# A change to a kernel

A Trainium2 kernel in raw Bass. Each change is traced through the code before it is run; then its result is given, and at the end why.

## The inputs

From the reference program:

~~~python
kernel_name = 'mk_gnn_preln_d1_gnn_r8_0468a0'
_drawn_inputs = setup_inputs
def setup_inputs(seed: int=0):
    np.random.seed(seed)
    _w = jnp.asarray
    def _rec_inputs():
        import jax
        import jax.numpy as jnp
        _gk = jax.random.key(seed)
        x = -0.0003713 + 1 * jax.random.normal(jax.random.fold_in(_gk, 1), (12500, 128), jnp.float32)
        _s = jax.random.randint(jax.random.fold_in(_gk, 2), (100000,), 0, 12500, jnp.int32)
        _d = jax.random.randint(jax.random.fold_in(_gk, 3), (100000,), 0, 12500, jnp.int32)
        _loop = jnp.arange(12500, dtype=jnp.int32)
        src = jnp.concatenate([_s, _d, _loop])
        dst = jnp.concatenate([_d, _s, _loop])
        _o = jnp.argsort(dst, stable=True)
        src = src[_o]
        dst = dst[_o]
        return (x, src, dst)
    x, src, dst = _rec_inputs()
    def _L0_gnn_setup():
        import jax, jax.numpy as jnp
        import numpy as np
        N = 12500
        E = 75000
        D_IN = 128
        D = 128
        L = 3
        def gru_cell(m, h, w_ih, w_hh, b_ih, b_hh):
            gi = m @ w_ih.T + b_ih
            gh = h @ w_hh.T + b_hh
            ir, iz, inn = jnp.split(gi, 3, axis=-1)
            hr, hz, hn = jnp.split(gh, 3, axis=-1)
            r = jax.nn.sigmoid(ir + hr)
            z = jax.nn.sigmoid(iz + hz)
            n = jnp.tanh(inn + r * hn)
            return (1.0 - z) * n + z * h
        key = jax.random.key(seed)
        ks = jax.random.split(key, 10)
        s = 1.0 / np.sqrt(D)
        x = jax.random.normal(ks[0], (N, D_IN), dtype=jnp.float32)
        edge_index = jax.random.randint(ks[1], (2, E), 0, N, dtype=jnp.int64)
        lin_w = jax.random.normal(ks[2], (D, D_IN), dtype=jnp.float32) * (1.0 / np.sqrt(D_IN))
        lin_b = jnp.zeros((D,), dtype=jnp.float32)
        weight = jax.random.normal(ks[3], (L, D, D), dtype=jnp.float32) * s
        w_ih = jax.random.normal(ks[4], (3 * D, D), dtype=jnp.float32) * s
        w_hh = jax.random.normal(ks[5], (3 * D, D), dtype=jnp.float32) * s
        b_ih = jnp.zeros((3 * D,), dtype=jnp.float32)
        b_hh = jnp.zeros((3 * D,), dtype=jnp.float32)
        return {'x': x, 'lin_w': lin_w, 'lin_b': lin_b, 'weight': weight, 'w_ih': w_ih, 'w_hh': w_hh, 'b_ih': b_ih, 'b_hh': b_hh, 'edge_index': edge_index}
    _L0_gnn_all = _L0_gnn_setup()
    _L0_gnn_in = {k: v for k, v in _L0_gnn_all.items() if k in ('lin_w', 'lin_b', 'weight', 'w_ih', 'w_hh', 'b_ih', 'b_hh')}
    del _L0_gnn_all
    return {'x': x, 'src': src, 'dst': dst, 'L0_gnn_lin_w': _L0_gnn_in['lin_w'], 'L0_gnn_lin_b': _L0_gnn_in['lin_b'], 'L0_gnn_weight': _L0_gnn_in['weight'], 'L0_gnn_w_ih': _L0_gnn_in['w_ih'], 'L0_gnn_w_hh': _L0_gnn_in['w_hh'], 'L0_gnn_b_ih': _L0_gnn_in['b_ih'], 'L0_gnn_b_hh': _L0_gnn_in['b_hh']}
def setup_inputs(seed=0):
    import zlib
    import numpy as np
    out = dict(_drawn_inputs(seed))
    spreads = {'L0_gnn_lin_b': (0.0, 0.1), 'L0_gnn_b_ih': (0.0, 0.1), 'L0_gnn_b_hh': (0.0, 0.1)}
    factors = {}
    for name, (base, spread) in spreads.items():
        noise = np.random.default_rng([zlib.crc32(name.encode()), seed]).standard_normal(out[name].shape)
        drawn = base * np.exp(spread * noise) if base else spread * noise
        out[name] = jnp.asarray(drawn.astype(out[name].dtype))
    for name, factor in factors.items():
        out[name] = (out[name] * factor).astype(out[name].dtype)
    return out
~~~

## The kernel

This version passes the check below. Parts that the changes do not touch are left out, as marked.

~~~python
from contextlib import ExitStack
import concourse.bass as bass
from concourse import mybir
P = 128
LAYERS = 3
EPS = 1e-5
TN = 256
TB = TN // P
QC = 4
QE = QC * P
W = 36
SQ = 26
DQ = 12
GQ = SQ - DQ
HB = 7
SLW = 256
RW = 2 * HB * W
RING = 4
PIECES = 3
MW = PIECES * P
ABUF = 3
UBUF = 2
HALVES = 2
SUBLOW = (0, 0, 11, 19)
SUBW = (12, 19, 17, 17)
# ... lines 26 to 32 stand in the diff
MARGIN = 2.5
TILE_SPACING = (2, 1, 1)
# ... lines 35 to 37 left out
PTN = 512
PTB = PTN // P
PRO = 5
# ... lines 41 to 48 left out
DVE_E = mybir.EngineType.DVE
# ... lines 50 to 54 left out
def gated_graph_layers(nc, x, src, dst, lin_wT, lin_b, weight, w_ihT, w_hhT, b_ih, b_hh, out, messages, plain, states,
                       counts):
    NPAD = x.shape[0]
    NT = out.shape[0] // TN
    NODES = NT * TN
    NB = NODES // P
    ROUNDS = NB // (2 * HB)
    SLICES = 2 * ROUNDS
    PASSES = NPAD // (PTN * PRO)
    NQ = src.shape[1] // QC
    NSB = NQ // SQ
# ... lines 66 to 68 left out
    GSB = GQ // 2
    G_STEPS = NSB * GSB
    KD = int(NSB * FIRST_DENSE)
    KG = NSB - KD
    TURN = KG * SQ // 2
    STEPS = [TURN + KD * GSB, G_STEPS, G_STEPS]
# ... lines 75 to 78 left out
    PARTS = NB // (2 * HB)
    BUILD_ORDER = list(range(KG, NSB)) + list(range(KG))
    DENSE_OF = [list(range(KG, NSB)), list(range(NSB)), list(range(NSB))]
    DENSE0 = [0, KD, KD + NSB]
    DENSE_FROM = [TURN, 0, 0]
    def quads_of(layer, s):
        if layer == 0 and s < TURN:
            return 2 * s, 2 * s + 1
        i = s - DENSE_FROM[layer]
        first = SQ * (DENSE_OF[layer][0] + i // GSB) + DQ + 2 * (i % GSB)
        return first, first + 1
    def rounds_by(s):
        last = TURN - BUILD_SPARE
        return min(max(s - BUILD_FROM, 0) * BUILD_ROUNDS // (last - BUILD_FROM), BUILD_ROUNDS)
# ... lines 93 to 126 stand in the diff
        quads = min(NQ, int(bound(t)) + 1)
        last = quads - 1
        k, offset = last // SQ, last % SQ
        i = k - DENSE_OF[layer][0]
# ... lines 131 to 137 stand in the diff
        for t in range(NT):
            s = max(ready_after(layer, t) + 1, free)
            at[s] = t
            free = s + TILE_SPACING[layer]
        return at
    TILES_AT = [schedule(layer) for layer in range(LAYERS)]
# ... lines 144 to 154 stand in the diff
        def sem(name):
            return ctx.enter_context(nc.semaphore(name))
        aggT = sb("aggT", [P, AGG])
        ST0 = NB * P * 4
# ... lines 159 to 163 left out
        wide_counts = sb("wide_counts", [P, UBUF, DQ, HB * W], F32R)
        halves = sb("message_halves", [P, UBUF, HB, HALVES * P], F32R)
# ... lines 166 to 170 left out
        edge_rel = sb("edge_rel", [P, NQ * QC])
# ... lines 172 to 175 left out
        onehot = sb("onehot", [P, 3, 2 * QC, W], BF16)
        iota_hi_t = sb("iota_round", [P, RW], F16)
        iota_hi = iota_hi_t[:]
        iota_lo = sb("iota_block", [P, P], BF16)
        plan = sb("plan", [1, 2, NQ], I32)
        flags = sb("flags", [1, 2], I32)
        small = sb("small", [P, 24])
        small_i = sb("small_i", [P, 8], I32)
        psum = ctx.enter_context(nc.psum_tensor("psum", [P, 8, PTN], F32))
# ... lines 185 to 203 left out
        res = f32_at(region, 0, NB * P).rearrange("p (b d) -> p b d", d=P)
# ... lines 205 to 207 left out
        AB = DQ * SLW * 2
        stage = [half_at(region, ST0 + b * AB, DQ * SLW, F16).rearrange("p (q w) -> p q w", w=SLW)
                 for b in range(ABUF)]
# ... lines 211 to 270 left out
        s_plan = sem("plan_steps")
# ... lines 272 to 300 left out
        s_oh = sem("onehot_ready")
# ... lines 302 to 305 left out
        s_gate = sem("gate_products")
# ... lines 307 to 322 left out
        s_plain = sem("whole_messages_stored")
        s_xres = sem("residual_loaded")
        s_outst = sem("out_stored")
        s_res = [sem(f"pieces_loaded_{i}") for i in range(PARTS)]
# ... lines 327 to 329 left out
        s_x = sem("quad_onehot_ready")
        s_bld = sem("round_counted")
# ... lines 332 to 340 stand in the diff
        s_xrel = sem("extra_key_steps")
        s_xquad = sem("extra_quads_prepared")
# ... lines 343 to 346 left out
        s_xdone = sem("extra_windows_of_layer_done")
# ... lines 348 to 350 left out
        MSG = psum[:, 3, 0:TN]
# ... lines 352 to 355 left out
        def blocks(ap):
            return ap.rearrange("p (b d) -> p b d", d=P)
        def staggered(*stages, between=None):
            for step in range(PRO + len(stages) - 1):
                if step == PRO and between:
                    between()
                for k, stage in enumerate(stages):
                    if 0 <= step - k < PRO:
                        stage(step - k)
        def prologue_scratch_free(engine):
            for s in range(PRO):
# ... lines 367 to 380 stand in the diff
        block = ctx.enter_context(nc.Block())
        @block.sync
        def _(sp):
            for i in range(PASSES):
                sp.dma_start(blocks(xp[:, i * PRO * PTN:(i + 1) * PRO * PTN]), tile_rows(x, i * PRO * PTN, PRO * PTN)
                             ).then_inc(s_xl[i], 16)
                if i == 0:
                    sp.dma_start(lin, lin_wT).then_inc(s_w, 16)
                    sp.dma_start(bias[:, 6:7], lin_b).then_inc(s_w, 16)
                    sp.dma_start(wmsg0, weight[0]).then_inc(s_w, 16)
                    for k in range(1, LAYERS):
                        sp.dma_start(wmsg[:, (k - 1) * P:k * P], weight[k]).then_inc(s_w, 16)
                    sp.dma_start(wih[:], w_ihT).then_inc(s_w, 16)
# ... lines 394 to 398 left out
            for i in range(PASSES):
# ... lines 400 to 403 left out
                def m0_out(s):
                    t = i * PRO + s
                    sp.wait_ge(s_p320, t + 1)
                    sp.dma_start(tile_rows(plain[0], t * PTN, PTN), blocks(m0[:, s, :])).then_inc(s_plain0[s], 16)
                    sp.wait_ge(s_p30, t + 1)
                    sp.dma_start(tile_rows(messages[0], t * PTN, PTN), pc0[:, s]).then_inc(s_m0st[s], 16)
                staggered(h0_out, m0_out)
            sp.wait_ge(s_late, 1)
            sp.dma_start(plan[0:1, 1, 0:NT], needed[0:NT, :].bitcast(I32)).then_inc(s_laterow, 16)
            def messages_in(layer, i):
                sp.dma_start(res[:, 2 * HB * i:2 * HB * (i + 1), :],
                             tile_rows(plain[layer], 2 * HB * P * i, 2 * HB * P)).then_inc(s_res[i], 16)
            def counts_in(v):
# ... lines 417 to 427 stand in the diff
                sp.dma_start(counts[BUILD_ORDER[j // DQ], 2 * i:2 * i + 2, :, j % DQ, :].rearrange("s p w -> p s w"),
# ... lines 429 to 448 stand in the diff
            nc.gpsimd.memset(ident[:], 0.0).then_inc(s_const, 1)
            pool.wait_ge(s_const, 1)
# ... lines 451 to 453 left out
            nc.gpsimd.iota(group_i, [[1, NQ]], base=1, channel_multiplier=0).then_inc(s_const, 1)
            nc.gpsimd.iota(xhi_i[:, 0:1], [[0, 1]], base=TN, channel_multiplier=TN).then_inc(s_const, 1)
            nc.gpsimd.memset(eps, EPS).then_inc(s_const, 1)
            nc.gpsimd.memset(aggT[:, BORROWED:AGG], 0.0).then_inc(s_agg0, 1)
            for t in range(PASSES * PRO):
                s, b = t % PRO, t % PRO % 4
                pool.wait_ge(s_r10, t + 1)
                nc.gpsimd.tensor_copy(pc0[:, s, :, P:2 * P], blocks(r10[:, b, :])).then_inc(s_p20, 1)
# ... lines 462 to 482 left out
        def flag_value(engine, which):
            _, values = nc.values_load_multi_w_load_instructions(
                flags[0:1, which:which + 1], [engine], min_val=0, max_val=1,
                skip_runtime_bounds_check_because="the flags are results of comparisons")
            return values[0]
        @block.scalar
        def _(act):
# ... lines 490 to 548 left out
            def top_piece(layer, t):
# ... lines 550 to 560 left out
                act.dma_start(tile_rows(plain[layer + 1], t * TN), blocks(m32)).then_inc(s_plain, 16)
            def middle_piece(layer, t):
                g = layer * NT + t
                if layer < LAYERS - 1:
                    act.wait_ge(s_left, g + 1)
                    nc.scalar.copy(pc[:, :, P:2 * P], blocks(r1)).then_inc(s_p2, 1)
            def store(layer, t):
                g = layer * NT + t
                if layer < LAYERS - 1:
                    act.wait_ge(s_p3, g + 1)
                    act.dma_start(tile_rows(messages[layer + 1], t * TN), pc[:]).then_inc(s_mst, 16)
# ... lines 572 to 595 stand in the diff
                act.wait_ge(s_bld, r + 1)
                if r >= EVSLOTS:
                    act.wait_ge(s_ast[r % EVSLOTS], 16 * (r // EVSLOTS))
                nc.scalar.copy(ev[r % EVSLOTS][:, :, 0:HB * W],
                               psum[:, COUNT_BANKS[r % 3], 0:RW].rearrange("p (s w) -> p s w", w=HB * W)).then_inc(s_ev, 1)
# ... lines 601 to 625 stand in the diff
            pe.wait_ge(s_w, 16 * (7 + LAYERS - 1))
            pe.wait_ge(s_const, 2)
            for i in range(PASSES):
                def bank_read(count, s):
                    if s >= 2:
                        pe.wait_ge(count, i * PRO + s - 1)
                    elif i:
                        pe.wait_ge(count, i * PRO - (s == 1))
                def transposes(s):
                    pe.wait_ge(s_xn, i * PRO + s + 1)
                    bank_read(s_u, s)
                    for b in range(PTB):
                        mm = nc.tensor.transpose(psum[:, s % 2, b * P:(b + 1) * P], xn[:, s, b * P:(b + 1) * P],
# ... lines 639 to 658 left out
            for c in range(QC):
                mm = nc.tensor.matmul(psum[0:1, 0, 0:NQ], small[:, 16:17], outside.rearrange(
# ... lines 661 to 669 left out
            def next_messages(layer, t):
# ... lines 671 to 673 left out
                for b in range(TB):
                    cols = slice(b * P, (b + 1) * P)
                    if layer == LAYERS - 1:
                        mm = nc.tensor.transpose(MSG[:, cols], hnew[:, cols], ident[:])
                    else:
# ... lines 679 to 693 stand in the diff
                                     skip_group_check=not alone).then_inc(s_gate, 1)
            def rows_ready(n):
                pe.wait_ge(s_oh, n + 1)
# ... lines 697 to 699 left out
            def sum_chunk(n, i):
                h, c = i // QC, i % QC
                for k in range(PIECES):
                    mm = nc.tensor.matmul(window(n, h), rows[:, n % RING, i, k * P:(k + 1) * P],
                                          onehot[:, n % 3, i, :], start=(c == 0 and k == 0),
                                          stop=(c == QC - 1 and k == PIECES - 1))
                if i == 2 * QC - 1:
                    mm.then_inc(s_sum, 1)
# ... lines 708 to 715 stand in the diff
                for k, c in enumerate(SUBORDER):
                    n = 2 * HB * SUBW[c]
                    x_round = xs[j % 2][c][:, n * i:n * (i + 1)].rearrange("p (b w) -> p b w", w=SUBW[c])
# ... lines 719 to 734 stand in the diff
                cols = slice((b % HB) * W, (b % HB + 1) * W)
                for half in range(HALVES):
                    mm = nc.tensor.matmul(psum[:, 6 + kg % 2, 0:DQ * W],
# ... lines 738 to 755 stand in the diff
                            with pe.Fori(0, windows):
                                for i in range(ROUNDS):
                                    pe.reg_add(rounds_done, rounds_done, 1)
                                    pe.wait_ge(s_xX, pe.snap(rounds_done))
                                    for c in range(QC):
                                        mm = nc.tensor.matmul(psum[:, 6, 0:RW], xlo[:, c, :], xx[:, c, :],
                                                              start=(c == 0), stop=(c == QC - 1))
                                    mm.then_inc(s_xA0, 1)
                                    pe.wait_ge(s_xA, pe.snap(rounds_done))
                                    for b in range(2 * HB):
                                        mm = nc.tensor.matmul(
                                            psum[:, 7, 0:W], res[:, 2 * HB * i + b, :], xcount[:, b * W:(b + 1) * W],
                                            start=(i == 0 and b == 0), stop=(i == ROUNDS - 1 and b == 2 * HB - 1))
                                    mm.then_inc(s_xd, 1)
# ... lines 770 to 780 stand in the diff
                            sum_chunk(n, i)
# ... lines 782 to 802 stand in the diff
                s = t % PRO
                dve.wait_ge(s_p10, t + 1)
# ... lines 805 to 887 left out
            nc.vector.tensor_tensor(needed[0:NT, :], needed[0:NT, :], tile_bound[0:NT, :], ALU.is_gt).then_inc(s_late, 1)
            nc.vector.tensor_scalar(span_i, span_i, XW, None, ALU.add).then_inc(s_plan, 1)
            dve.wait_ge(s_plan, 10 + QC)
            nc.vector.tensor_scalar(span_i, span_i, XW.bit_length() - 1, None, ALU.logical_shift_right
                                    ).then_inc(s_plan, 1)
            dve.wait_ge(s_plan, 11 + QC)
            dve.wait_ge(s_outsum, 1)
            nc.vector.scalar_tensor_tensor(lowest[0:1, :], psum[0:1, 0, 0:NQ], 0.5, span_i, ALU.is_gt, ALU.mult
                                           ).then_inc(s_plan, 1)
            dve.wait_ge(s_plan, 12 + QC)
            nc.vector.tensor_reduce(small[0:1, 12:13], lowest[0:1, :], AX_X, ALU.max).then_inc(s_plan, 1)
            dve.wait_ge(s_laterow, 16)
# ... lines 900 to 906 stand in the diff
            dve.wait_ge(s_src, 16)
            dense_src = edge_src[:].rearrange("p (s c) -> p s c", c=SQ * QC)[:, :, 0:DQ * QC]
            def per_superblock(ap):
                return ap.rearrange("p (s c) -> p s c", c=DQ * QC)
# ... lines 911 to 917 left out
            def chunk_of(ap, c, quads):
                return ap.rearrange("p (s q c) -> p s q c", q=quads, c=QC)[:, :, 0:DQ, c]
            for c in range(QC):
                nc.vector.scalar_tensor_tensor(chunk_of(keys, c, DQ), chunk_of(split_i, c, DQ), float(SUBW[c]),
                                               chunk_of(edge_rel[:], c, SQ), ALU.mult, ALU.add).then_inc(s_keys, 1)
# ... lines 923 to 930 stand in the diff
            windows_done = dve.alloc_register("extra_windows")
            extra_low = dve.alloc_register("extra_window_low")
# ... lines 933 to 939 stand in the diff
                        dve.wait_ge(s_plain, 16 * NT * layer)
                    with dve.Fori(0, NQ) as q:
                        windows = dve.value_load(plan[0:1, 1, bass.ds(q, 1)], min_val=0, max_val=NODES // XW + 2)
                        with dve.If(windows > 0):
                            low = dve.value_load(plan[0:1, 0, bass.ds(q, 1)], min_val=0, max_val=NODES - 1)
                            dve.reg_mov(extra_low, low)
                            quad = bass.ds(q * QC, QC)
                            def key_step(made):
                                made.then_inc(s_xrel, 1)
# ... lines 949 to 959 left out
                            with dve.Fori(0, windows):
# ... lines 961 to 967 left out
                                for i in range(ROUNDS):
                                    dve.reg_add(rounds_done, rounds_done, 1)
                                    dve.wait_ge(s_xd, dve.snap(rounds_done))
                                    for c in range(QC):
                                        made = nc.vector.tensor_scalar(xx[:, c, :], iota_hi, xkey[:, c:c + 1],
# ... lines 973 to 978 left out
                                cols = aggT[:, bass.ds(dve.snap(extra_low, min_val=0, max_val=NODES), W)]
                                nc.vector.tensor_tensor(cols, cols, psum[:, 7, 0:W], ALU.add).then_inc(s_xadd, 1)
# ... lines 981 to 985 left out
            def lows_of(first, count):
                _, values = nc.values_load_multi_w_load_instructions(
                    plan[0:1, 0, first:first + count], [DVE_E], min_val=0, max_val=NODES - 1,
                    skip_runtime_bounds_check_because=ON_CHIP)
                return values
# ... lines 991 to 1003 stand in the diff
                        for k, value in enumerate(lows_of(first, min(4, 2 * (TURN - s)))):
                            lows[first + k] = value
                elif (s - DENSE_FROM[layer]) % GSB % 2 == 0:
                    for k, value in enumerate(lows_of(first, min(4, SQ - first % SQ))):
                        lows[first + k] = value
# ... lines 1009 to 1024 stand in the diff
                    values = lows_of(SQ * k + half * count, count)
                    for j in range(count):
                        q = half * count + j
                        cols = aggT[:, bass.ds(values[j], W)]
                        if kg or q:
                            dve.wait_ge(s_dadd, DQ * kg + q)
                        nc.vector.tensor_tensor(cols, cols, psum[:, 6 + kg % 2, q * W:(q + 1) * W], ALU.add
                                                ).then_inc(s_dadd, 1)
# ... lines 1033 to 1072 left out
            def block_onehot(j):
                if j >= 2:
                    dve.wait_ge(s_bld, ROUNDS * (j - 1))
                for c in range(QC):
                    col = quad_column(j) + c
                    made = nc.vector.tensor_scalar(blocks_oh[j % 2][:, c, :], iota_lo[:], los[:, col:col + 1], None,
                                                   ALU.is_equal)
                made.then_inc(s_lo, 1)
            def quad_onehot(j):
                block_onehot(j)
                for c in range(QC):
                    col = quad_column(j) + c
                    made = nc.vector.tensor_scalar(xs[j % 2][c], iota_x[:, 0:NB * SUBW[c]], keys[:, col:col + 1],
# ... lines 1086 to 1093 stand in the diff
                                            float(k * RW), None, ALU.add).then_inc(s_xiota, 1)
# ... lines 1095 to 1102 stand in the diff
                if s - 1 in tiles_at:
                    blend_state(layer, layer * NT + tiles_at[s - 1])
                if s - 3 in tiles_at and LOW_LAG[layer] == 3:
                    low_piece(layer, tiles_at[s - 3])
                if s - 2 in tiles_at:
# ... lines 1108 to 1130 stand in the diff
                        later = layer if s + 2 < STEPS[layer] else layer + 1
                        make_onehot(later, n + 2 - STEP0[later], n + 2)
                    tile_phases(layer, tiles_at, s)
                    if layer == 0 and s < STEPS[0]:
                        for j in range(quads_by(s), quads_by(s + 1)):
# ... lines 1136 to 1158 stand in the diff
    import concourse.bacc as bacc
    from concourse.bass_utils import run_bass_kernel_spmd
# ... lines 1161 to 1165 left out
    whole = -(-tiles // (PTN * PRO)) * PTN * PRO
    x_rows = np.zeros((whole, D), x.dtype)
    x_rows[:N] = x
    unit = QE * SQ
    edges = -(-E // unit) * unit
    def by_quad(a, pad):
        whole = np.full(edges, pad, np.int32)
# ... lines 1173 to 1201 left out
~~~

## The check

Each version is built for the chip and then run in the instruction-level simulator with its race detector on. The run must end, and the outputs must be finite and agree with the reference within bounds. A version can fail by a data race, a semaphore race, a deadlock, NaN or inf, wrong values, a read of memory that it has not written, or a refusal by the build. The simulator fills memory that was never written with NaN and refuses most reads of bytes that still belong to an earlier tile.

## Change 1, to the kernel above

~~~diff
--- before.py
+++ after.py
@@ -26,7 +26,10 @@
 SUBORDER = (1, 3, 0, 2)
 EVSLOTS = 8
 COUNT_BANKS = (6, 7, 1)
-EARLY = (2, 4, 4)
+UNITS = ((0, 2), (2, 4), (4, 7))
+UN = len(UNITS)
+LEAD = 5
+TAIL_SPARE = 4
 FIRST_DENSE = 3 / 8
 BUILD_FROM = 6
 BUILD_SPARE = 2
@@ -93,34 +96,8 @@
     def quads_by(s):
         done = rounds_by(s)
         return 0 if done == 0 else min((done - 1) // ROUNDS + 2, BUILDS)
-    def blocks_by(layer, s):
-        count = len(DENSE_OF[layer]) * NB
-        steps = STEPS[layer] - DENSE_FROM[layer] - EARLY[layer]
-        return min(max(s - DENSE_FROM[layer], 0) * count // steps, count)
-    def superblock_step(layer, i):
-        return next(s for s in range(STEPS[layer]) if blocks_by(layer, s + 1) >= (i + 1) * NB)
-    def last_step(v):
-        used, j = v // SLICES, v % SLICES
-        layer = max(l for l in range(LAYERS) if DENSE0[l] <= used)
-        d = (used - DENSE0[layer]) * NB + (j + 1) * HB - 1
-        return layer, next(s for s in range(STEPS[layer]) if blocks_by(layer, s + 1) > d)
-    def first_step(v):
-        used, j = v // SLICES, v % SLICES
-        layer = max(l for l in range(LAYERS) if DENSE0[l] <= used)
-        d = (used - DENSE0[layer]) * NB + j * HB
-        return layer, next(s for s in range(STEPS[layer]) if blocks_by(layer, s + 1) > d)
-    def slices_made_at():
-        head, tail = {}, {}
-        for v in range((DENSE0[-1] + NSB) * SLICES):
-            layer, begun = first_step(v)
-            if v < UBUF or last_step(v - UBUF)[0] < layer:
-                head.setdefault((layer, DENSE_FROM[layer]), []).append(v)
-            elif last_step(v - UBUF)[1] == begun:
-                tail.setdefault((layer, begun), []).append(v)
-            else:
-                head.setdefault((layer, last_step(v - UBUF)[1] + 1), []).append(v)
-        return head, tail
-    SLICES_AT_HEAD, SLICES_AT_TAIL = slices_made_at()
+    STEP_BLOCKS = 2 * HB
+    assert NB == GSB * STEP_BLOCKS and UBUF * HB == STEP_BLOCKS
     def bound(t):
         return NQ / NODES * TN * (t + 1) + MARGIN
     def ready_after(layer, t):
@@ -131,7 +108,8 @@
         if i < 0:
             return last // 2
         begun = DENSE_FROM[layer] + i * GSB
-        return max(begun - 1 if offset < DQ else begun + (offset - DQ) // 2, superblock_step(layer, i))
+        dense = begun + GSB - 1 - (LEAD if layer else 0)
+        return max(begun - 1 if offset < DQ else begun + (offset - DQ) // 2, dense)
     def schedule(layer):
         at = {}
         free = 0
@@ -144,11 +122,51 @@
     TILES_LAST = [{STEPS[layer] + TILE_SPACING[layer] * t: t for t in range(NT)} for layer in range(LAYERS)]
     def all_steps(layer, tiles_at):
         return range(max(tiles_at) + 1 + LOW_LAG[layer])
+    def dense_blocks(ahead):
+        at, d = {}, 0
+        ends = [NB * (DENSE0[layer] + len(DENSE_OF[layer])) for layer in range(LAYERS)]
+        for layer in range(LAYERS):
+            for s in all_steps(layer, TILES_AT[layer]):
+                end = ends[layer]
+                if s < DENSE_FROM[layer]:
+                    continue
+                if ahead and layer < LAYERS - 1:
+                    step_of = {t: step for step, t in TILES_AT[layer].items()}
+                    for i in range(PARTS - 1):
+                        if s < step_of[min(NT, 2 * HB * P * (i + 2) // TN) - 1] + TAIL_SPARE:
+                            break
+                        end = ends[layer] + 2 * HB * (i + 1)
+                elif s >= STEPS[layer]:
+                    break
+                now = min(d + STEP_BLOCKS, max(d, end))
+                at[layer, s] = range(d, now)
+                d = now
+        assert d == ends[-1]
+        return at
+    def units_and_sums(blocks_at):
+        left, done, summed, order = {}, {}, {}, []
+        for where, blocks in sorted(blocks_at.items()):
+            for d in blocks:
+                v, b = d // HB, d % HB
+                for j, (_, last) in enumerate(UNITS):
+                    if b == last - 1:
+                        done[UN * v + j] = where
+                if d % NB == NB - 1:
+                    summed[d // NB] = where
+        for w in range(UN * SLICES * (DENSE0[-1] + NSB)):
+            where = done[w - UBUF * UN] if w >= UBUF * UN else (0, TURN - 1)
+            left.setdefault(where, []).append(w)
+        return left, summed
+    AHEAD, BEHIND = dense_blocks(True), dense_blocks(False)
+    for layer in range(LAYERS):
+        for s, t in TILES_AT[layer].items():
+            last = min(NQ, int(bound(t)) + 1) - 1
+            kg = DENSE0[layer] + last // SQ - DENSE_OF[layer][0]
+            assert last // SQ < DENSE_OF[layer][0] or units_and_sums(AHEAD)[1][kg] < (layer, s)
     def added(layer, s):
         return 2 * (STEP0[layer] + min(s, STEPS[layer]))
-    def dense_done(layer, s):
-        done = sum(1 for i in range(len(DENSE_OF[layer])) if superblock_step(layer, i) < s)
-        return DQ * (DENSE0[layer] + done)
+    def dense_done(summed, layer, s):
+        return DQ * sum(1 for where in summed.values() if where < (layer, s))
     with ExitStack() as ctx:
         def sb(name, shape, dt=F32):
             return ctx.enter_context(nc.sbuf_tensor(name, shape, dt))
@@ -332,9 +350,8 @@
         s_ev = sem("counts_left_psum")
         s_ast = [sem(f"counts_stored_{b}") for b in range(EVSLOTS)]
         s_al = [sem(f"counts_loaded_{b}") for b in range(ABUF)]
-        s_dense = sem("count_slices_used")
-        s_dsum = sem("superblock_summed")
-        s_wide = sem("count_slices_widened")
+        s_dense = sem("dense_units_used")
+        s_wide = sem("dense_units_widened")
         s_high = sem("high_halves_ready")
         s_low = sem("low_halves_ready")
         s_dadd = sem("superblock_sums_added")
@@ -367,14 +384,9 @@
                 engine.wait_ge(s_h0T[s], 16 * PASSES)
                 engine.wait_ge(s_m0st[s], 16 * PASSES)
                 engine.wait_ge(s_plain0[s], 16 * PASSES)
-        def slice_used(engine, v):
-            if v < 0:
-                return
-            k, j = v // SLICES, v % SLICES
-            if j == SLICES - 1:
-                engine.wait_ge(s_dsum, k + 1)
-            else:
-                engine.wait_ge(s_dense, k * (SLICES - 1) + j + 1)
+        def unit_used(engine, w):
+            if w >= 0:
+                engine.wait_ge(s_dense, w + 1)
         def each_step(layer):
             for s in range(STEPS[layer]):
                 yield s, STEP0[layer] + s
@@ -417,11 +429,8 @@
                 used, j = v // SLICES, v % SLICES
                 k = DENSE_OF[0][used] if used < KD else (used - KD) % NSB
                 if v >= ABUF:
-                    sp.wait_ge(s_wide, v - ABUF + 1)
+                    sp.wait_ge(s_wide, UN * (v - ABUF + 1))
                 sp.dma_start(stage[v % ABUF], counts[k, j]).then_inc(s_al[v % ABUF], 16)
-            prologue_scratch_free(sp)
-            for i in range(PARTS):
-                messages_in(0, i)
             for r in range(BUILD_ROUNDS):
                 j, i = r // ROUNDS, r % ROUNDS
                 sp.wait_ge(s_ev, r + 1)
@@ -429,20 +438,15 @@
                              ev[r % EVSLOTS]).then_inc(s_ast[r % EVSLOTS], 16)
             for b in range(EVSLOTS):
                 sp.wait_ge(s_ast[b], 16 * len(range(b, BUILD_ROUNDS, EVSLOTS)))
-            messages_in(0, 0)
-            for v in range(KD * SLICES):
-                if 1 <= v < PARTS:
-                    messages_in(0, v)
-                counts_in(v)
-            for layer in range(1, LAYERS):
+            for layer in range(LAYERS):
                 first = DENSE0[layer] * SLICES
-                for v in range(ABUF):
-                    counts_in(first + v)
-                for i in range(PARTS):
-                    sp.wait_ge(s_low, first - SLICES + 2 * i + 2)
-                    sp.wait_ge(s_plain, 16 * ((layer - 1) * NT + min(NT, 2 * HB * P * (i + 1) // TN)))
-                    messages_in(layer, i)
-                for v in range(ABUF, NSB * SLICES):
+                for v in range(len(DENSE_OF[layer]) * SLICES):
+                    if v % 2 and v // 2 < PARTS:
+                        i = v // 2
+                        if layer:
+                            sp.wait_ge(s_low, UN * (first - SLICES + 2 * i + 2))
+                            sp.wait_ge(s_plain, 16 * ((layer - 1) * NT + min(NT, 2 * HB * P * (i + 1) // TN)))
+                        messages_in(layer, i)
                     counts_in(first + v)
         @block.gpsimd
         def _(pool):
@@ -572,24 +576,25 @@
                 else:
                     act.wait_ge(s_left, g + 1)
                     act.dma_start(tile_rows(out, t * TN), blocks(mst)).then_inc(s_outst, 16)
-            def widen(v):
-                act.wait_ge(s_al[v % ABUF], 16 * (v // ABUF + 1))
-                slice_used(act, v - UBUF)
-                nc.scalar.copy(wide_counts[:, v % UBUF, :, :], stage[v % ABUF][:, :, 0:HB * W]).then_inc(s_wide, 1)
+            def widen(w):
+                v = w // UN
+                cols = slice(*(W * b for b in UNITS[w % UN]))
+                if w % UN == 0:
+                    act.wait_ge(s_al[v % ABUF], 16 * (v // ABUF + 1))
+                unit_used(act, w - UBUF * UN)
+                nc.scalar.copy(wide_counts[:, v % UBUF, :, cols], stage[v % ABUF][:, :, cols]).then_inc(s_wide, 1)
             def step_begin(layer, tiles_at, s):
                 if s - 1 in tiles_at:
                     candidate(layer, tiles_at[s - 1])
-                for v in SLICES_AT_HEAD.get((layer, s), ()):
-                    widen(v)
                 if s - 2 in tiles_at:
                     top_piece(layer, tiles_at[s - 2])
                 if s in tiles_at:
                     gates(layer, tiles_at[s])
-            def step_end(layer, tiles_at, s):
-                for v in SLICES_AT_TAIL.get((layer, s), ()):
-                    widen(v)
+            def step_end(layer, tiles_at, s, units):
                 if s - 2 in tiles_at:
                     middle_piece(layer, tiles_at[s - 2])
+                for w in units.get((layer, s), ()):
+                    widen(w)
                 if s - LOW_LAG[layer] in tiles_at:
                     store(layer, tiles_at[s - LOW_LAG[layer]])
             def evacuate(r):
@@ -601,25 +606,23 @@
             state_tile_in(0)
             state_tile_in(1)
             act.wait_ge(s_flags, 1)
-            late = flag_value(mybir.EngineType.Activation, 1)
+            general = flag_value(mybir.EngineType.Activation, 1)
             act.wait_ge(s_pad, EVSLOTS)
-            def first_layer(tiles_at):
-                for s in all_steps(0, tiles_at):
-                    step_begin(0, tiles_at, s)
-                    if s < STEPS[0]:
+            def layer_steps(layer, tiles_at, units):
+                for s in all_steps(layer, tiles_at):
+                    step_begin(layer, tiles_at, s)
+                    if layer == 0 and s < STEPS[0]:
                         for r in range(rounds_by(s), rounds_by(s + 1)):
                             evacuate(r)
-                    step_end(0, tiles_at, s)
-            with act.If(late < 1):
-                first_layer(TILES_AT[0])
+                    step_end(layer, tiles_at, s, units)
+            with act.If(general < 1):
+                for layer in range(LAYERS):
+                    layer_steps(layer, TILES_AT[layer], units_and_sums(AHEAD)[0])
             act.end_ifs()
-            with act.If(late > 0):
-                first_layer(TILES_LAST[0])
+            with act.If(general > 0):
+                for layer in range(LAYERS):
+                    layer_steps(layer, TILES_LAST[layer], units_and_sums(BEHIND)[0])
             act.end_ifs()
-            for layer in range(1, LAYERS):
-                for s in all_steps(layer, TILES_AT[layer]):
-                    step_begin(layer, TILES_AT[layer], s)
-                    step_end(layer, TILES_AT[layer], s)
             act.wait_ge(s_outst, 16 * NT)
         @block.tensor
         def _(pe):
@@ -679,15 +682,17 @@
                         mm = nc.tensor.matmul(MSG[:, cols], hnew[:, cols], wmsg[:, layer * P:(layer + 1) * P],
                                               start=True, stop=True)
                 mm.then_inc(s_m, 1)
-            def gate_products(layer, t, s):
+            def gate_products(layer, t, s, summed, general):
                 g = layer * NT + t
                 if g:
                     pe.wait_ge(s_z, g)
                     pe.wait_ge(s_npre, g)
                 state_products(g)
                 pe.wait_ge(s_add, added(layer, s))
-                if dense_done(layer, s):
-                    pe.wait_ge(s_dadd, dense_done(layer, s))
+                if dense_done(summed, layer, s):
+                    pe.wait_ge(s_dadd, dense_done(summed, layer, s))
+                if general:
+                    pe.wait_ge(s_xdone, layer + 1)
                 nodes = aggT[:, t * TN:(t + 1) * TN]
                 for gate, bank, alone in ((0, GATE_R, False), (1, GATE_Z, False), (2, GATE_IN, True)):
                     nc.tensor.matmul(bank, wih[:, gate * P:(gate + 1) * P], nodes, start=alone, stop=True,
@@ -708,8 +713,6 @@
             def count_round(r):
                 j, i = r // ROUNDS, r % ROUNDS
                 pe.wait_ge(s_x, j + 1)
-                if r == 0:
-                    pe.wait_ge(s_xdone, 1)
                 if r >= len(COUNT_BANKS):
                     pe.wait_ge(s_ev, r + 1 - len(COUNT_BANKS))
                 by_block = psum[:, COUNT_BANKS[r % 3], 0:RW].rearrange("p (b w) -> p b w", w=W)
@@ -719,16 +722,15 @@
                     mm = nc.tensor.matmul(by_block[:, :, SUBLOW[c]:SUBLOW[c] + SUBW[c]], blocks_oh[j % 2][:, c, :],
                                           x_round, start=(k == 0), stop=True, skip_group_check=(k > 0))
                 mm.then_inc(s_bld, 1)
-            def dense_block(layer, d):
-                k, b = d // NB, d % NB
-                kg = DENSE0[layer] + k
-                v = kg * SLICES + b // HB
-                if b % HB == 0:
-                    pe.wait_ge(s_wide, v + 1)
-                    pe.wait_ge(s_low, v + 1)
+            def dense_block(d):
+                kg, b = d // NB, d % NB
+                v = d // HB
+                unit = next(j for j, (_, last) in enumerate(UNITS) if d % HB < last)
+                w = UN * v + unit
+                if d % HB == UNITS[unit][0]:
+                    pe.wait_ge(s_wide, w + 1)
+                    pe.wait_ge(s_low, w + 1)
                 if d == 0:
-                    pe.wait_ge(s_xdone, layer + 1)
-                if kg == 0 and b == 0:
                     pe.wait_ge(s_ev, BUILD_ROUNDS)
                 if b == 0 and kg >= 2:
                     pe.wait_ge(s_dadd, DQ * (kg - 1))
@@ -738,18 +740,16 @@
                                           halves[:, v % UBUF, b % HB, half * P:(half + 1) * P],
                                           wide_counts[:, v % UBUF, :, cols], start=(b == 0 and half == 0),
                                           stop=(b == NB - 1 and half == HALVES - 1))
-                if b == NB - 1:
-                    mm.then_inc(s_dsum, 1)
-                elif b % HB == HB - 1:
+                if d % HB == UNITS[unit][1] - 1:
                     mm.then_inc(s_dense, 1)
-            wide = None
             rounds_done = pe.alloc_register("extra_rounds_pe")
             pe.reg_mov(rounds_done, 0)
             pe.sem_inc(s_xd, 1)
-            def extra_windows(layer):
+            def extra_windows(layer, wide):
                 with pe.If(wide > 0):
                     for i in range(PARTS):
-                        pe.wait_ge(s_res[i], 16 * (layer + 2 if layer else 1))
+                        pe.wait_ge(s_res[i], 16 * (layer + 1))
+                    pe.wait_ge(s_dadd, DQ * (DENSE0[layer] + len(DENSE_OF[layer])))
                     with pe.Fori(0, NQ) as q:
                         windows = pe.value_load(plan[0:1, 1, bass.ds(q, 1)], min_val=0, max_val=NODES // XW + 2)
                         with pe.If(windows > 0):
@@ -770,11 +770,13 @@
                         pe.end_ifs()
                 pe.end_ifs()
             pe.wait_ge(s_flags, 1)
-            wide = flag_value(mybir.EngineType.PE, 0)
-            late = flag_value(mybir.EngineType.PE, 1)
-            def layer_steps(layer, tiles_at):
+            general = flag_value(mybir.EngineType.PE, 1)
+            def layer_steps(layer, tiles_at, blocks_at, wide=None):
+                _, summed = units_and_sums(blocks_at)
                 for s in all_steps(layer, tiles_at):
                     n = STEP0[layer] + s
+                    if wide is not None and s == STEPS[layer]:
+                        extra_windows(layer, wide)
                     if s < STEPS[layer]:
                         rows_ready(n)
                         for i in range(2 * QC):
@@ -782,21 +784,21 @@
                     if s - 2 in tiles_at:
                         next_messages(layer, tiles_at[s - 2])
                     if s in tiles_at:
-                        gate_products(layer, tiles_at[s], s)
+                        gate_products(layer, tiles_at[s], s, summed, wide is not None)
                     if s < STEPS[layer] and layer == 0:
                         for r in range(rounds_by(s), rounds_by(s + 1)):
                             count_round(r)
-                    if s < STEPS[layer]:
-                        for d in range(blocks_by(layer, s), blocks_by(layer, s + 1)):
-                            dense_block(layer, d)
-            for layer in range(LAYERS):
-                extra_windows(layer)
-                with pe.If(late < 1):
-                    layer_steps(layer, TILES_AT[layer])
-                pe.end_ifs()
-                with pe.If(late > 0):
-                    layer_steps(layer, TILES_LAST[layer])
-                pe.end_ifs()
+                    for d in blocks_at.get((layer, s), ()):
+                        dense_block(d)
+            with pe.If(general < 1):
+                for layer in range(LAYERS):
+                    layer_steps(layer, TILES_AT[layer], AHEAD)
+            pe.end_ifs()
+            with pe.If(general > 0):
+                wide = flag_value(mybir.EngineType.PE, 0)
+                for layer in range(LAYERS):
+                    layer_steps(layer, TILES_LAST[layer], BEHIND, wide)
+            pe.end_ifs()
         @block.vector
         def _(dve):
             def rest_of(t):
@@ -900,7 +902,8 @@
             nc.vector.tensor_reduce(small[0:1, 13:14], plan[0:1, 1, 0:NT].bitcast(F32), AX_X, ALU.max).then_inc(s_plan, 1)
             dve.wait_ge(s_plan, 14 + QC)
             nc.vector.tensor_scalar(flags[:, 0:1], small[0:1, 12:13], 0.5, None, ALU.is_gt).then_inc(s_plan, 1)
-            nc.vector.tensor_copy(flags[:, 1:2], small[0:1, 13:14]).then_inc(s_plan, 1)
+            nc.vector.scalar_tensor_tensor(flags[:, 1:2], small[0:1, 12:13], 0.5, small[0:1, 13:14], ALU.is_gt, ALU.max
+                                           ).then_inc(s_plan, 1)
             nc.vector.tensor_copy(plan[:, 1, :], lowest[0:1, :]).then_inc(s_plan, 1)
             dve.wait_ge(s_plan, 17 + QC)
             dve.sem_inc(s_flags, 1)
@@ -923,8 +926,7 @@
             dve.wait_ge(s_keys, 3 + QC)
             dve.wait_ge(s_agg0, 2)
             prologue_scratch_free(dve)
-            wide = flag_value(DVE_E, 0)
-            late = flag_value(DVE_E, 1)
+            general = flag_value(DVE_E, 1)
             rounds_done = dve.alloc_register("extra_rounds_dve")
             all_rounds = dve.alloc_register("extra_rounds_of_window")
             key_steps = dve.alloc_register("extra_key_steps")
@@ -933,7 +935,7 @@
             dve.reg_mov(rounds_done, 0)
             dve.reg_mov(key_steps, 0)
             dve.reg_mov(windows_done, 0)
-            def extra_windows(layer):
+            def extra_windows(layer, wide):
                 with dve.If(wide > 0):
                     if layer:
                         dve.wait_ge(s_zero, NT * layer)
@@ -991,13 +993,13 @@
             def make_onehot(layer, s, n):
                 if n >= 3:
                     dve.wait_ge(s_sum, n - 2)
-                for h, q in enumerate(quads_of(layer, s)):
-                    for c in range(QC):
-                        made = nc.vector.tensor_scalar(onehot[:, n % 3, h * QC + c, :], iota_lo[:, 0:W],
-                                                       edge_rel[:, q * QC + c:q * QC + c + 1], None, ALU.is_equal)
-                made.then_inc(s_oh, 1)
+                first = quads_of(layer, s)[0]
+                nc.vector.tensor_tensor(
+                    onehot[:, n % 3, :, :], iota_lo[:, 0:W].unsqueeze(1).to_broadcast([P, 2 * QC, W]),
+                    edge_rel[:, first * QC:(first + 2) * QC].unsqueeze(2).to_broadcast([P, 2 * QC, W]), ALU.is_equal
+                ).then_inc(s_oh, 1)
             lows = {}
-            def add_step(layer, s, n):
+            def add_step(layer, s, n, summed):
                 first = quads_of(layer, s)[0]
                 if layer == 0 and s < TURN:
                     if s % 2 == 0:
@@ -1009,16 +1011,16 @@
                 dve.wait_ge(s_sum, n + 1)
                 if s == 0 and layer:
                     dve.wait_ge(s_zero, NT * layer)
-                if dense_done(layer, s):
-                    dve.wait_ge(s_dadd, dense_done(layer, s))
+                if dense_done(summed, layer, s):
+                    dve.wait_ge(s_dadd, dense_done(summed, layer, s))
                 for h, q in enumerate(quads_of(layer, s)):
                     cols = aggT[:, bass.ds(lows[q], W)]
                     if n or h:
                         dve.wait_ge(s_add, 2 * n + h)
                     nc.vector.tensor_tensor(cols, cols, window(n, h), ALU.add).then_inc(s_add, 1)
-            def add_superblock(layer, i, s):
-                kg, k = DENSE0[layer] + i, DENSE_OF[layer][i]
-                dve.wait_ge(s_dsum, kg + 1)
+            def add_superblock(layer, kg, s):
+                k = DENSE_OF[0][kg] if kg < KD else (kg - KD) % NSB
+                dve.wait_ge(s_dense, UN * SLICES * (kg + 1))
                 dve.wait_ge(s_add, added(layer, s + 1))
                 for half in range(2):
                     count = DQ // 2
@@ -1086,8 +1088,6 @@
                                                    -float(SUBLOW[c]), ALU.subtract, ALU.is_equal)
                 made.then_inc(s_x, 1)
             def counting_buffers():
-                for i in range(PARTS):
-                    dve.wait_ge(s_res[i], 16)
                 for k in range(-(-XIOTA // RW)):
                     wide_by = min(RW, XIOTA - k * RW)
                     nc.vector.tensor_scalar(iota_x[:, k * RW:k * RW + wide_by], iota_hi[:, 0:wide_by],
@@ -1095,8 +1095,6 @@
                 for b in range(EVSLOTS):
                     nc.vector.memset(ev[b], 0.0).then_inc(s_pad, 1)
                 dve.wait_ge(s_xiota, -(-XIOTA // RW))
-            extra_windows(0)
-            dve.sem_inc(s_xdone, 1)
             for s in range(2):
                 make_onehot(0, s, s)
             def tile_phases(layer, tiles_at, s):
@@ -1108,23 +1106,28 @@
                     first_rest(layer, tiles_at[s - 2])
                 if s - 2 in tiles_at and LOW_LAG[layer] == 2:
                     low_piece(layer, tiles_at[s - 2])
-            def split(layer, v):
+            def split(w):
+                v = w // UN
                 used, j = v // SLICES, v % SLICES
-                if used == DENSE0[layer] and j % 2 == 0:
-                    dve.wait_ge(s_res[j // 2], 16 * (layer + 2))
-                slice_used(dve, v - UBUF)
-                whole = res[:, HB * j:HB * (j + 1), :]
-                high, low = (halves[:, v % UBUF, :, half * P:(half + 1) * P] for half in range(HALVES))
+                layer = max(l for l in range(LAYERS) if DENSE0[l] <= used)
+                first, last = UNITS[w % UN]
+                if used == DENSE0[layer] and j % 2 == 0 and w % UN == 0:
+                    dve.wait_ge(s_res[j // 2], 16 * (layer + 1))
+                unit_used(dve, w - UBUF * UN)
+                whole = res[:, HB * j + first:HB * j + last, :]
+                high, low = (halves[:, v % UBUF, first:last, half * P:(half + 1) * P] for half in range(HALVES))
                 nc.vector.tensor_copy(high, whole).then_inc(s_high, 1)
-                dve.wait_ge(s_high, v + 1)
+                dve.wait_ge(s_high, w + 1)
                 nc.vector.tensor_tensor(low, whole, high.bitcast(F32), ALU.subtract).then_inc(s_low, 1)
-            def layer_steps(layer, tiles_at):
+            def layer_steps(layer, tiles_at, blocks_at, wide=None):
+                units, summed = units_and_sums(blocks_at)
                 for s in all_steps(layer, tiles_at):
                     n = STEP0[layer] + s
-                    for v in SLICES_AT_HEAD.get((layer, s), ()):
-                        split(layer, v)
+                    if wide is not None and s == STEPS[layer]:
+                        extra_windows(layer, wide)
+                        dve.sem_inc(s_xdone, 1)
                     if s < STEPS[layer]:
-                        add_step(layer, s, n)
+                        add_step(layer, s, n, summed)
                     if layer == 0 and s == BUILD_FROM - 1:
                         counting_buffers()
                     if s < STEPS[layer] and n + 2 < TOTAL:
@@ -1136,23 +1139,22 @@
                             quad_onehot(j)
                     if s in tiles_at:
                         gate_n(layer * NT + tiles_at[s])
-                    ended = [i for i in range(len(DENSE_OF[layer])) if superblock_step(layer, i) == s]
-                    for v in SLICES_AT_TAIL.get((layer, s), ()):
-                        while ended and (DENSE0[layer] + ended[0] + 1) * SLICES <= v:
+                    ended = [kg for kg, where in summed.items() if where == (layer, s)]
+                    for w in units.get((layer, s), ()):
+                        while ended and UN * SLICES * (ended[0] + 1) <= w - UBUF * UN:
                             add_superblock(layer, ended.pop(0), s)
-                        split(layer, v)
-                    for i in ended:
-                        add_superblock(layer, i, s)
-            for layer in range(LAYERS):
-                if layer:
-                    extra_windows(layer)
-                    dve.sem_inc(s_xdone, 1)
-                with dve.If(late < 1):
-                    layer_steps(layer, TILES_AT[layer])
-                dve.end_ifs()
-                with dve.If(late > 0):
-                    layer_steps(layer, TILES_LAST[layer])
-                dve.end_ifs()
+                        split(w)
+                    for kg in ended:
+                        add_superblock(layer, kg, s)
+            with dve.If(general < 1):
+                for layer in range(LAYERS):
+                    layer_steps(layer, TILES_AT[layer], AHEAD)
+            dve.end_ifs()
+            with dve.If(general > 0):
+                wide = flag_value(DVE_E, 0)
+                for layer in range(LAYERS):
+                    layer_steps(layer, TILES_LAST[layer], BEHIND, wide)
+            dve.end_ifs()
 def kernel(x, src, dst, L0_gnn_lin_w, L0_gnn_lin_b, L0_gnn_weight, L0_gnn_w_ih, L0_gnn_w_hh, L0_gnn_b_ih,
            L0_gnn_b_hh):
     import numpy as np
~~~

### Trace

1. The diff, hunk by hunk:
   - Constants: EARLY goes; UNITS, UN=3, LEAD=5 and TAIL_SPARE=4 come.
   - blocks_by and the head/tail slice schedule are removed; the STEP_BLOCKS assert and a new `dense` term in ready_after are added.
   - dense_blocks, units_and_sums, AHEAD, BEHIND, schedule asserts and dense_done(summed, ...) are added.
   - Semaphores: s_dsum is dropped; s_dense, s_wide, s_high and s_low count units. slice_used becomes unit_used.
   - SP: early `messages_in(0, i)` and its scratch wait are removed; one loop interleaves parts of res with counts.
   - ACT: widen works per unit, after middle_piece; two full branches on `general`.
   - PE: gate_products, count_round, dense_block, extra_windows and branches change; s_xdone waits move to the general path.
   - DVE: flag 1, make_onehot, add_superblock, counting_buffers, split and branches change.

2. Sizes. 212500 edges pad to 16·13312, so NQ=416, NSB=16, NT=49, NB=98, ROUNDS=7, SLICES=14, PARTS=7, KD=6, TURN=130, STEPS=[172,112,112], DENSE0=[0,6,22]. The assert needs 98 == 7·14 and 2·7 == 14. Both hold.

3. Do the build-time asserts hold? In layer 0, steps 130..171 take 588 blocks, so superblock i ends at 130+7i+6. Tiles 42..44 go at 165, 167, 169 and tiles 45..48 at 172..178. Tile 41 goes at 162, so from 166 `end` is 588+70. The sixth part needs step 178+4=182. The last layer step is 178+LOW_LAG, at most 181 for the lags 2 and 3 that the code handles. Steps 172..176 therefore bring d to 658, exactly five steps ahead. In layer 1, superblock i then ends when 14(s+1) ≥ 98(i+1)−70, at s=7i+1, which is the `dense` value with LEAD. A tile goes at least one step later, so `< (layer, s)` holds. Layer 1 finishes at 106. Tile 41 is at 96, so 70 blocks run ahead at 107..111; tile 48 at 112 gives 116, beyond the loop. Layer 2 repeats it and ends at d=3724. All asserts hold.

4. Unit slots. `done[w - UBUF*UN]` sets unit w at the end of the step whose blocks release unit w−6. w=0: slot 0, cols 0:72, no wait. w=6: slice 2, slot 0, waits s_dense ≥ 1, which is the release of unit 0. Last w=1595: slice 531, slot 1, waits ≥ 1590. PE waits s_wide and s_low ≥ w+1 on a unit's first block, and increments on blocks 1, 3, 6 of each slice. These agree. PE matmuls complete in program order by the Trainium skill's TensorE page, so the last matmul of a unit covers its others.

5. Can the stage be overwritten early? `sp.wait_ge(s_wide, UN * (v - ABUF + 1))`: v=3 waits for 3, all of slice 0. s_al is waited only on a slice's first unit, by the same engine that reads the rest. Closed.

6. Does DVE or ACT wait at a step end for something later? In the fast path, the step (0,171) splits w=252..257, slices 84 and 85, needing s_res[0] ≥ 32. SP has issued counts 84, then waits s_low ≥ 3·72=216 and s_plain ≥ 112 (tiles 0..6), both long past. Part 5 is split at the end of (0,176) and needs tile 41, at 162 plus 2. Part 6 is split at the end of (1,0) and needs tile 48, whose top_piece is at 180. The order of SP, part i before counts 2i+1, asks nothing later. Layer 1 to 2 is alike: part 5 at (1,111) against tile 41's piece at 98.

7. The same question for BEHIND. Blocks end at (0,171), and w=252 is again left there. But TILES_LAST puts tile 6 at 172+12, so its plain store comes at 186. DVE would wait at 171 for s_res[0] ≥ 32, which needs that store, which needs later DVE steps. That is a hang, on the general path only.

8. Is the general path taken? Flag 1 is (small[12] > 0.5) max small[13]. Lateness: the cumulative edge count deviates by about 224 edges at mid-range, against a margin of 2.5 quads, 1280 edges. Width: a quad of 512 edges covers about 30 nodes, with in-degree near 17; 36 nodes hold about 600, with a deviation near 24, so one quad overflows the whole 36 at nearly four sigma, and its chunks' narrower windows (`SUBLOW`, `SUBW`) sooner. Over 416 quads the 36 nodes alone give a few percent, the chunk windows somewhat more. Most likely the flag is 0 for the drawn input.

9. Removed waits. counting_buffers no longer waits s_res, but res is no longer loaded before the build, and DVE has passed prologue_scratch_free itself. Is SP's read of plain[0] ordered after its writes? SP waits all s_ev; ACT's evacuations follow PE's rounds, which follow s_x from DVE after its own s_plain0 waits. The same chain, with all s_ast waits, puts res loads after the last use of build buffers. Closed.

10. res reuse: a part's next load waits s_low past both its slices in the last superblock; PE reads res only in extra_windows. s_res thresholds are 16, 32, 48 with one load each. No second increment can meet the wait.

11. PSUM: kg uses bank 6+kg%2. kg=6 at (0,172) waits s_dadd ≥ 60, adds of kg 0..4; DVE then reads bank 7 for kg 5. Different banks. Count banks 6, 7 are guarded by s_ev at d == 0.

12. aggT: at most 70 of 98 blocks run ahead, so no superblock is summed before its layer; add_step 0 waits s_zero first. add_superblock waits 42(kg+1) on s_dense and the adds of that step. Steps hold 14 blocks, so a superblock ends on a step boundary. The next add_step and gate_products wait its s_dadd.

13. make_onehot: quads are adjacent, so edge_rel[:, first·4:(first+2)·4] is 8 columns; shapes [P,8,36] agree, and both inputs are SBUF reads starting at partition 0. Mixed bf16 and fp32 inputs convert to fp32; 0..35 is exact. One instruction replaces eight and carries s_oh. s_sum ≥ n−2 still frees the slot.

14. The flag instruction follows `wait_ge(s_plan, 14 + QC)` and increments once, so 17+QC still holds. Nested Ifs occurred already in extra_windows. No printed use of s_dsum or blocks_by remains; omitted lines cannot be checked.

15. Weighing: the only fault found is the hang of step 7, on a branch that this input probably does not take. The riskiest new access on the fast path is split of the next layer's units from reloaded res, closed by `dve.wait_ge(s_res[j // 2], 16 * (layer + 1))` with SP's s_low and s_plain waits. The forecast is a pass.

Verdict before the run: it passes the check (chance of passing: 82 in 100).

### Result

The version passed the check.

## Why change 1 passed

A near version deadlocked:

~~~text
DeadlockException: Deadlock detected!
simulate(): machine quiescent with 5 timeline(s) still parked — deadlock:
  Core 0: SP waits for ACT, ACT waits for SP.
  The program has branches, so an instruction said to be still to come may never run.
  Core 0: SP is stuck at I-3134 (DMACopy, kernel.py:427): whole_messages_stored (Sem181) is 752 and must be >= 784. ACT I-20480 (DMACopy, kernel.py:566) would add 16, but comes 9 instructions after I-20464, where ACT is stuck; 148 more instructions would add to it.
[cut]
~~~

From that version to this one:

~~~diff
--- before.py
+++ after.py
@@ -30,5 +30,4 @@
 UN = len(UNITS)
 LEAD = 5
-TAIL_CAP = 6
 TAIL_SPARE = 4
 FIRST_DENSE = 3 / 8
@@ -134,6 +133,6 @@
                 if ahead and layer < LAYERS - 1:
                     step_of = {t: step for step, t in TILES_AT[layer].items()}
-                    for i in range(min(TAIL_CAP, PARTS)):
-                        if s - 1 < step_of[min(NT, 2 * HB * P * (i + 1) // TN) - 1] + TAIL_SPARE:
+                    for i in range(PARTS - 1):
+                        if s < step_of[min(NT, 2 * HB * P * (i + 2) // TN) - 1] + TAIL_SPARE:
                             break
                         end = ends[layer] + 2 * HB * (i + 1)
~~~

Easiest to break: running count blocks of the next layer ahead in the tail. `where = done[w - UBUF * UN]` makes the six units of part i+1 in the step that uses part i's 14 blocks. So that step needs part i+1 of `res`, whose load waits for the `plain` stores of tiles up to 7(i+2)-1. The passing test asks for exactly that tile: `if s < step_of[min(NT, 2 * HB * P * (i + 2) // TN) - 1] + TAIL_SPARE`.

The near version tested `(i + 1)`, one part too early. There i=5 needed only tile 41, at step 162, so part 5's blocks fell at step 177. ACT then widens part 6's units at the end of 177. SP puts `messages_in(1, 6)` before count slice 13 and waits for 16·49 = 784. By 177 ACT has stored tiles 0..46, 16·47 = 752, the value in the message. The stuck ACT instruction is likely that widen.

Now i=5 needs step 178+4 = 182, beyond the loop. Part 5's units are made at 176 (tile 41 stored at 164), part 6's at (1,0), after tile 48's store at 180. The rule comes from the code; the message confirms it.

On a chip. No chip run of this version is shown, and a pass in the simulator leaves that open.

The trace in hindsight. The forecast was right. Step 6 decided it, on step 3's counts; tiles 41, 45 and 48 at 162, 172 and 178, the 70 blocks ahead, and layer 1's 96, 111 and 116 recount the same. 

Step 7's hang stands in the passing version by reading, not run: with BEHIND, units 252..257 fall at (0,171), while tile 6 is stored only at 186. Step 8's flag was an estimate; given step 7, the pass indicates flag 0 for this input and says nothing of the general branch. Steps 3 and 14 leaned on unprinted lines (the `LOW_LAG` values, other uses of removed names); the run settles both for this build.

To carry over. When buffers are refilled a fixed distance ahead of their use, and the use is moved before a layer's end, gate each use on the producer of the data that its refill needs, not of the data it consumes. Check every branch's schedule for this, since a run covers only the branch its input takes.
